# A change to a kernel

A Trainium2 kernel in raw Bass. Each change is traced through the code before it is run; then its result is given, and at the end why.

## The inputs

From the reference program:

~~~python
kernel_name = 'mk_seq_preln_d1_jaxref_r8_7f64cf'
_drawn_inputs = setup_inputs
def setup_inputs(seed: int=0):
    np.random.seed(seed)
    _w = jnp.asarray
    def _L0_attn_setup():
        import jax, jax.numpy as jnp
        import numpy as np
        B, S, D, H = (2, 256, 256, 16)
        HD = D // H
        def _alibi_slopes(num_heads):
            ratio = 2.0 ** (-8.0 / num_heads)
            return ratio ** jnp.arange(1, num_heads + 1, dtype=jnp.float32)
        key = jax.random.key(seed)
        ks = jax.random.split(key, 9)
        sd = 1.0 / np.sqrt(D)
        inp = {'x': jax.random.normal(ks[0], (B, S, D), dtype=jnp.float32)}
        for i, name in enumerate(['Wq', 'Wk', 'Wv', 'Wo']):
            inp[name] = jax.random.normal(ks[1 + i], (D, D), dtype=jnp.float32) * sd
        for i, name in enumerate(['bq', 'bk', 'bv', 'bo']):
            inp[name] = jax.random.normal(ks[5 + i], (D,), dtype=jnp.float32) * 0.02
        return inp
    _L0_attn_in = _L0_attn_setup()
    def _L0_ffn_setup():
        import jax, jax.numpy as jnp
        import numpy as np
        EPS = 1e-08
        def _quantize(w):
            gamma = jnp.mean(jnp.abs(w))
            return jnp.clip(jnp.round(w / (gamma + EPS)), -1.0, 1.0)
        def _bitlinear(x, w):
            return jnp.matmul(x, _quantize(w).T)
        key = jax.random.key(seed)
        k1, k2, k3, k4 = jax.random.split(key, 4)
        d, h = (256, 704)
        x = jax.random.normal(k1, (4, 256, d), dtype=jnp.float32)
        w1 = jax.random.normal(k2, (h, d), dtype=jnp.float32)
        w2 = jax.random.normal(k3, (h, d), dtype=jnp.float32)
        w3 = jax.random.normal(k4, (d, h), dtype=jnp.float32)
        return {'x': x, 'w1': w1, 'w2': w2, 'w3': w3}
    _L0_ffn_in = _L0_ffn_setup()
    _d = {'L0_attn_x': _L0_attn_in['x'], 'L0_attn_Wq': _L0_attn_in['Wq'], 'L0_attn_bq': _L0_attn_in['bq'], 'L0_attn_Wk': _L0_attn_in['Wk'], 'L0_attn_bk': _L0_attn_in['bk'], 'L0_attn_Wv': _L0_attn_in['Wv'], 'L0_attn_bv': _L0_attn_in['bv'], 'L0_attn_Wo': _L0_attn_in['Wo'], 'L0_attn_bo': _L0_attn_in['bo'], 'L0_ffn_w1': _L0_ffn_in['w1'], 'L0_ffn_w2': _L0_ffn_in['w2'], 'L0_ffn_w3': _L0_ffn_in['w3']}
    _x0 = _d['L0_attn_x']
    _d['L0_attn_x'] = jax.random.normal(jax.random.fold_in(jax.random.key(seed), 1), (1, 2048, 256), dtype=_x0.dtype)
    del _x0
    return _d
def setup_inputs(seed=0):
    import zlib
    import numpy as np
    out = dict(_drawn_inputs(seed))
    spreads = {}
    factors = {'L0_attn_bq': 6.572, 'L0_attn_bk': 8.0}
    for name, (base, spread) in spreads.items():
        noise = np.random.default_rng([zlib.crc32(name.encode()), seed]).standard_normal(out[name].shape)
        drawn = base * np.exp(spread * noise) if base else spread * noise
        out[name] = jnp.asarray(drawn.astype(out[name].dtype))
    for name, factor in factors.items():
        out[name] = (out[name] * factor).astype(out[name].dtype)
    return out
~~~

## The kernel

This version passes the check below. Parts that the changes do not touch are left out, as marked.

~~~python
import concourse.bass as bass
from concourse import mybir
from contextlib import ExitStack
def preln_layer(nc, x, Wq, bq, Wk, bk, Wv, bv, Wo, bo, w1, w2, w3, alibi, out):
    F32, F32R, BF16 = mybir.dt.float32, mybir.dt.float32r, mybir.dt.bfloat16
    ALU = mybir.AluOpType
    ACT = mybir.ActivationFunctionType
    AX = mybir.AxisListType
    _, T, D = x.shape
    FH = w1.shape[0]
    H = 16
    HD = D // H
    P = 128
    CH = 512
    NCH = T // CH
    TPC = CH // P
    G = 4
    NHG = H // G
    KT = D // P
    GM = NHG // KT
    FT = (FH + P - 1) // P
    FROWS = [min(P, FH - i * P) for i in range(FT)]
    HALF = CH // 2
    EPS = 1e-5
    QEPS = 1e-8
    NEG = -3.0e38
    VW = HD + 1
    R_HALF = 2 * HD
    R_ALIBI = R_HALF
    R_END = P
    R_MAX = R_END - 2
    SHIFT = -32.0
    KSLOTS, QSLOTS, PSLOTS, KPOOL = 7, 3, 11, 5
    SBANKS, RING, SIDE_AFTER = 3, 4, 1
    K_DMAS, Q_DMAS, PART_DMAS, FIRST = 3, 2, 2, 4
    units = [(c, hg) for c in range(NCH) for hg in range(NHG)]
    NU = len(units)
    n_steps = [TPC * (c + 1) for c, _ in units]
    first_step = [sum(n_steps[:u]) for u in range(NU + 1)]
    NS = first_step[NU]
    phase0 = [first_step[c * NHG] for c in range(NCH)] + [NS]
    steps = [(u, j) for u in range(NU) for j in range(n_steps[u])]
    on_diag = [j >= TPC * units[u][0] for u, j in steps]
    diag_before = [sum(on_diag[:s]) for s in range(NS + 1)]
    piece0 = [sum(units[v][0] + 1 for v in range(u)) for u in range(NU + 1)]
    pieces = [(u, i) for u in range(NU) for i in range(units[u][0] + 1)]
    def n_turns(u):
        return G * TPC * (units[u][0] + 1)
    def turn_of(u, k):
        return k // (G * TPC), k // TPC % G, k % TPC
    def swap_step(u):
        v = u - 1
        return first_step[u] - (3 if n_steps[v] > TPC else 2)
    LOADS_AT, TURNS_AT = [None, 2, 6, 6], 8
    def turns_start(u):
        s0 = swap_step(u - 1) if u >= 2 else 0
        c, hg = units[u]
        return max(s0, phase0[c - 1] + TURNS_AT) if hg == 0 and c >= 1 else s0
    def pre_groups(c):
        return ([("xT", c, k) for k in range(KT)] + [(w, c, m) for m in range(KT) for w in "kq"]
                + [("v", c, i) for i in range(TPC // 2)])
    weight_groups = [("w", i, k) for i in range(3) for k in range(2)]
    def post_groups(c):
        up = [[("up", c, h, m) for m in range(FT)] for h in range(2)]
        if c == NCH - 1:
            return ([("wo", c, 0), ("wo", c, 1), ("x2T", c, 0)] + up[0][:2] + [("x2T", c, 1)] + up[0][2:]
                    + up[1][:2] + [("down", c, 0)] + up[1][2:] + [("down", c, 1)])
        return ([("wo", c, 0), ("wo", c, 1), None, None, None, ("x2T", c, 0)] + up[0]
                + [("x2T", c, 1), ("down", c, 0)] + up[1] + [None, ("down", c, 1)])
    POST_AT, NORM_AT = [None, 10, 22, 41], [None, 8, 19, 39]
    late = [("up", NCH - 2, 1, FT - 2), ("up", NCH - 2, 1, FT - 1), ("down", NCH - 2, 1)]
    side = [None] * NS
    for c in range(NCH):
        lst = pre_groups(c + 1) if c + 1 < NCH else []
        if c == 0:
            lst = [None, lst[6], lst[7], ("gamma",), None, lst[4], None, lst[5], None, None]
        lst = lst + (weight_groups if c == 0 else [None] * (POST_AT[c] - len(lst)) + post_groups(c - 1))
        for i, g in enumerate(lst):
            if g and g not in late:
                side[phase0[c] + i] = g
    LN_AT = {0: 12, 1: 27, 2: -9, 3: -9}
    TERN_STEPS, EARLY_TURNS = range(4, 10), [3, 2, 2, 2, 2]
    SIDE_COST = {"xT": (0.9, 0), "k": (1.7, 0), "q": (1.7, 0), "v": (1.7, 0.6), "w": (0.4, 0), "wo": (1.7, 1.4), "gamma": (0.4, 0.3),
                 "x2T": (0.4, 0.6), "up": (0.9, 0.4), "down": (2.6, 0.6)}
    STEP_COST = 1.0, 1.7
    def turn_weight(u, k):
        i, h, t = turn_of(u, k)
        return 0.16 + 0.44 * (1 if i < units[u][0] else (t + 1) / TPC)
    def vector_room(s):
        c, ph = units[steps[s][0]][0], s - phase0[units[steps[s][0]][0]]
        cost = SIDE_COST.get(side[s] and side[s][0], (0, 0))
        u, j = steps[s]
        live = min(1, 1 - (j - TPC * c) / TPC)
# ... lines 94 to 98 left out
        if c >= 1 and ph == 5:
            room -= 0.3
        return max(room, 0.3)
    step_turns = [[] for _ in range(NS)]
    step_swap = [None] * NS
    for u in range(1, NU):
        a, b = turns_start(u), swap_step(u)
        room = [vector_room(s) for s in range(a, b)]
        weight = [turn_weight(u, k) for k in range(n_turns(u))]
        s, done = a, 0.0
        for k in range(n_turns(u)):
            while (done + weight[k] / 2) / sum(weight) > sum(room[:s - a + 1]) / sum(room):
                s += 1
            step_turns[s].append((u, k))
            done += weight[k]
        step_swap[b] = u
    def swap_after(s, h):
        if h == 0 and s and step_swap[s - 1] and n_steps[step_swap[s - 1] - 1] > TPC:
            return step_swap[s - 1]
        if h == G - 1 and step_swap[s] and n_steps[step_swap[s] - 1] == TPC:
            return step_swap[s]
        return None
    def turns_after(s, h):
        t = step_turns[s]
        return t[(len(t) * h + G - 1) // G:(len(t) * (h + 1) + G - 1) // G]
    head_first = pre_groups(0)[:-1]
    V01, XT, K10, Q10 = pre_groups(0)[-1], pre_groups(1)[:KT], ("k", 1, 0), ("q", 1, 0)
    head_between = {3: (V01, 0), 5: (V01, 1), 6: (XT[0], None), 7: (XT[1], None), 10: (K10, 0), 12: (K10, 1), 15: (Q10, 0)}
    head_groups = head_first + [V01, *XT, K10, Q10]
    head_splits = [g for g in head_first if g[0] in "kq"]
    HEAD_BANKS = [0, 1, 2, 3, 0, 1, 2, 3, 0, 1, 2, 1]
    WARM_UP = 30
    post = post_groups(NCH - 1)
    tail_groups = [("ctxT",), late[0], ("ctxB",), late[1], *post[0:2], late[2], *post[2:]]
    order = head_groups + [g for g in side if g] + tail_groups
    number = {g: i for i, g in enumerate(order)}
    READS_LAST = {"gamma": "v", "ctxT": "v", "ctxB": "a", "xT": "a", "k": "a", "q": "a", "v": "v", "w": "a", "wo": "v",
                  "x2T": "v", "up": "v", "down": "v"}
    def reads_last(g):
        return "v" if g in head_splits else READS_LAST[g[0]]
    NHEAD, NTAIL0 = len(head_groups), len(order) - len(tail_groups)
    in_s_bank, prev_user, emptied = [], [], []
    last = {}
    for i, g in enumerate(order):
        b = HEAD_BANKS[i] if i < NHEAD else (i - NTAIL0) % (1 + SBANKS) if i >= NTAIL0 else 0
        in_s_bank.append(b)
        prev_user.append(last.get(b) if b else None)
        last[b] = i
        e = reads_last(g)
        emptied.append((e, 1 + sum(reads_last(q) == e for q in order[:i])))
    def ring_groups(groups):
        return [("side", *g) for g in groups if in_s_bank[number[g]] == 0]
    ring_use = ring_groups(head_first)
    for k in range(n_turns(0)):
        ring_use += [("turn", 0, k)]
        ring_use += ring_groups([head_between[k][0]] if k in head_between and not head_between[k][1] else [])
    ring_use += [("swap", 0)]
    for s in range(NS):
        for h in range(G):
            ring_use += [("turn", *use) for use in turns_after(s, h)]
            if h == SIDE_AFTER and side[s]:
                ring_use += [("side", *side[s])]
            ring_use += [("swap", swap_after(s, h))] if swap_after(s, h) else []
    ring_use += ring_groups(tail_groups)
    use_no = {x: i for i, x in enumerate(ring_use)}
    turns_to, ready_to = [0], [0]
    for use in ring_use:
        turns_to.append(turns_to[-1] + (use[0] == "turn"))
        ready_to.append(ready_to[-1] + (use[0] != "side"))
    splits = [g for g in order if g[0] in "kq"]
    split_no = {g: i for i, g in enumerate(splits)}
    halves = [g for g in order if g[0] in ("x2T", "up")]
    half_no = {g: i for i, g in enumerate(halves)}
    ups = [g for g in order if g[0] == "up"]
    up_no = {g: i for i, g in enumerate(ups)}
    parts = nc.dram_tensor("parts", (2, NCH, NHG, HD, 2, G, CH), F32, kind="Internal").ap()
    alibi_parts = nc.dram_tensor("alibi_parts", (2, H, T), F32, kind="Internal").ap()
    rden_dram = nc.dram_tensor("rden_dram", (NCH, H, CH), F32, kind="Internal").ap()
    ctx_dram = nc.dram_tensor("ctx_dram", (NCH, NHG, G, 32, CH), F32, kind="Internal").ap()
    es = ExitStack()
    with es:
        def sb(name, shape, dt=F32):
            return es.enter_context(nc.sbuf_tensor(name, shape, dt))
        def sem(name):
            return es.enter_context(nc.semaphore(name))
        kst = sb("kst", [P, KSLOTS, G, CH], F32R)
        qst = sb("qst", [P, QSLOTS, G, CH], F32R)
        probs = sb("probs", [P, PSLOTS, CH])
        vals = sb("vals", [P, T // P, H, VW])
        xin = sb("xin", [P, TPC, D])
        xnT = sb("xnT", [P, KT, CH])
        wq_s, wk_s, wv_s, wo_s = (sb(n, [P, KT, D]) for n in ("wq_s", "wk_s", "wv_s", "wo_s"))
        w1T, w2T = sb("w1T", [P, KT, FH], F32R), sb("w2T", [P, KT, FH], F32R)
        w3T = sb("w3T", [P, FT, D], F32R)
        qk_f = sb("qk_f", [P, CH])
        qk_hl = sb("qk_hl", [P, 2, 2, CH])
        hl_2 = probs[:, 7:11, :].rearrange("p (i a) n -> p i a n", i=2)
        w_raw = [qk_hl[:, 1, i, :].rearrange("p (k n) -> p k n", k=KT) for i in range(2)]
        ctx_raw = sb("ctx_raw", [P, CH])
        work = sb("work", [P, 5120])
        ctx_c = work[:, 0:1024].rearrange("p (m n) -> p m n", m=KT)
        den_c = work[:, 1024:2048].rearrange("p (m n) -> p m n", m=KT)
        xn2 = work[:, 1024:2048].rearrange("p (t n) -> p t n", t=TPC)
        x1 = work[:, 2048:3072].rearrange("p (t n) -> p t n", t=TPC)
        ctx_n = qk_f[:, :].rearrange("p (t n) -> p t n", t=TPC)
        th = work[:, 3072:3584].rearrange("p (i n) -> p i n", i=2)
        hid = work[:, 3584:4096].rearrange("p (i n) -> p i n", i=2)
        fin = work[:, 4608:5120].rearrange("p (t n) -> p t n", t=2)
        w_at = [0, KT * FH + FT * D]
        w_abs = work[:, KT * FH:w_at[1]]
        ones = ctx_raw[:, 0:P]
# ... lines 210 to 241 left out
        pS = es.enter_context(nc.psum_tensor("pS", [P, SBANKS, CH], F32))
        pO = es.enter_context(nc.psum_tensor("pO", [P, CH], F32))
        pM = es.enter_context(nc.psum_tensor("pM", [P, RING, CH], F32))
        def x1_of(c):
            return x1 if c < NCH - 1 else xin[:, :, :]
# ... lines 247 to 249 left out
        def x2T_of(g):
            return x2T_last if g[1:3] == (NCH - 1, 1) else x2T[:, :, :, :]
        def hT_of(g):
            return hT_last if g[1:3] == (NCH - 1, 1) else hT[:, :, :, :]
        def hi_lo(i):
            return hl_2[:, i % 2, :, :] if i in (2, 3) else qk_hl[:, i % 2, :, :]
        def bank(g):
            b = in_s_bank[number[g]]
            return pM[:, use_no[("side", *g)] % RING, :] if b == 0 else pS[:, b - 1, :]
        x_in = sem("x_in")
        wqk_in = sem("wqk_in")
# ... lines 261 to 317 left out
        def diag(u, j):
            return max(0, j - TPC * units[u][0]) * P
        def max_bank(x):
            return pM[:, use_no[x] % RING, :]
        def need_ring_bank(eng, x):
            i = use_no[x] - RING
            if i >= 0 and ring_use[i][0] == "turn":
                eng.wait_ge(max_free, turns_to[i + 1])
            elif i >= 0 and ring_use[i][0] == "swap":
                eng.wait_ge(mT_ok, ring_use[i][1] + 1)
            elif i >= 0:
                need_empty(eng, ring_use[i][1:])
        def k_loads(n):
            return 16 * (K_DMAS * (n // KSLOTS + 1) + (FIRST - K_DMAS + 1 if n % KSLOTS == 0 else 0))
        def q_loads(v):
            return 16 * (Q_DMAS * (v // QSLOTS + 1) + (FIRST - Q_DMAS if v % QSLOTS == 0 else 0))
        def den_rows(c):
            return P if c < NCH - 1 else P - P // NHG
        def need_split(eng, g):
            if g in head_splits:
                need_empty(eng, g)
            else:
                eng.wait_ge(split_ok, split_no[g] - len(head_splits) + 1)
        def need_side(eng, g):
            eng.wait_ge(side_ready, number[g] + 1)
        def need_empty(eng, g):
            e, n = emptied[number[g]]
            eng.wait_ge(side_a if e == "a" else side_v, n)
        @block.sync
        def _(sp):
            def load_x(c):
                if c >= 1:
                    need_side(sp, ("xT", c - 1, KT - 1))
                sp.dma_start(xin[:, :, :], x[0, c * CH:(c + 1) * CH, :].rearrange("(t p) d -> p t d", p=P))\
                    .then_inc(x_in, 16)
            def load_x1(c):
                if c == 0:
                    need_side(sp, weight_groups[-1])
                elif c < NCH - 1:
                    need_empty(sp, ("down", c - 1, 1))
                else:
                    need_side(sp, ("xT", c, KT - 1))
                sp.dma_start(x1_of(c), x[0, c * CH:(c + 1) * CH, :].rearrange("(t p) d -> p t d", p=P))\
                    .then_inc(x1_in if c < NCH - 1 else xlast_in, 16)
            def store_parts(g):
                i = split_no[g]
                w = 0 if g[0] == "q" else 1
                need_split(sp, g)
                for part in range(2):
                    sp.dma_start(parts[w, g[1], g[2] * GM:(g[2] + 1) * GM, :, part, :, :], hi_lo(i)[:, part, :])\
                        .then_inc(parts_out[i % 2], 16)
            def parts_there(w, c, hg):
                i = split_no[(w, c, hg * G * HD // P)]
                sp.wait_ge(parts_out[i % 2], PART_DMAS * 16 * (i // 2 + 1))
            def part_rows(w, c, hg):
                return parts[w, c, hg, :, :, :, :]
            def load_k(n):
# ... lines 375 to 379 left out
                if n < KPOOL:
                    sp.wait_ge(k_rows, n + 1)
                elif n < KSLOTS:
                    sp.wait_ge(k_rows_v, n - KPOOL + 1)
                hg = units[v][1]
# ... lines 385 to 389 left out
            def load_q(v):
                c, hg = units[v]
                parts_there("q", c, hg)
                if v >= QSLOTS:
                    sp.wait_ge(scores_ready, G * first_step[v - QSLOTS + 1])
                if v < QSLOTS:
                    sp.wait_ge(q_rows, v + 1)
                for a in range(2):
                    src = part_rows(0, c, hg)[:, a:a + 1, :, :].rearrange("d a h n -> d a (h n)")
                    sp.dma_start(qst[a * P // 2:a * P // 2 + R_HALF, v % QSLOTS, :, :].bitcast(F32),
                                 src.to_broadcast([HD, 2, G * CH])).then_inc(q_in[v % QSLOTS], 16)
# ... lines 401 to 414 left out
            def alibi_rows(n):
                v, i = pieces[n]
                hg = units[v][1]
                sp.dma_start(kst[R_ALIBI:R_ALIBI + 2, n % KSLOTS, :, :].bitcast(F32),
                             alibi_parts[:, hg * G:(hg + 1) * G, i * CH:(i + 1) * CH])\
                    .then_inc(k_in[n % KSLOTS], 16)
            def load_m(v):
                sp.wait_ge(mT_ok, v + 1)
                sp.dma_start(qst[R_MAX:R_MAX + 2, v % QSLOTS, :, :].bitcast(F32).rearrange("a h (t n) -> a (h t) n", n=P),
                             mT[:, :]).then_inc(m_in, 16)
            def store_ctx(u):
                sp.wait_ge(ctx_saved, u + 1)
                c, hg = units[u]
                sp.dma_start(ctx_dram[c, hg, :, :, :].rearrange("h r n -> (h r) n"), ctx_raw[:, :])\
                    .then_inc(ctx_out, 16)
            def ctx_rows(c, m):
                return P if c < NCH - 1 or m < KT - 1 else P - G * HD
            def load_ctx(c):
                sp.wait_ge(ctx_out, 16 * (NHG * (c + 1) - (c == NCH - 1)))
                need_side(sp, ("wo", c - 1, 1) if c >= 1 else weight_groups[-1])
                by_head = ctx_dram[c, :, :, :, :].rearrange("g h r n -> (g h) r n")
                n = den_rows(c)
                sp.dma_start(dens[0:n, :], by_head[0:n * H // P, HD, :].rearrange("h (i n) -> h i n", i=P // H))\
                    .then_inc(den_in, 16)
                for m in range(KT):
                    r, h0 = ctx_rows(c, m), m * P // HD
                    sp.dma_start(ctx_c[0:r, m, :], by_head[h0:h0 + r // HD, 0:HD, :])\
                        .then_inc(ctx_in, 16)
# ... lines 443 to 454 left out
            def store_out(c, h):
                need_empty(sp, ("down", c, h))
                t0 = c * CH + h * HALF
                sp.dma_start(out[0, t0:t0 + HALF, :].rearrange("(t p) d -> p t d", p=P), fin)\
                    .then_inc(out_done, 16)
            def load_raw(i, w):
                full = (FT - 1) * P
                sp.dma_start(w_rows[i][:, 0:FT - 1, :], w[0:full, :].rearrange("(t p) n -> p t n", p=P))\
                    .then_inc(raw_in[i], 16)
                sp.dma_start(w_rows[i][0:FH - full, FT - 1, :], w[full:FH, :]).then_inc(raw_in[i], 16)
# ... lines 465 to 523 left out
            for s, (u, j) in enumerate(steps):
                c, hg = units[u]
                ph = s - phase0[c]
                g = side[s - 1] if s else None
                if g and g[0] in "kq":
                    store_parts(g)
# ... lines 530 to 557 left out
        def _(pool):
            chain = [0]
            def link(ins):
                chain[0] += 1
                ins.then_inc(pself, 1)
                pool.wait_ge(pself, chain[0])
            def norm_ctx(c):
                pool.wait_ge(ctx_in, 16 * 2 * KT * (c + 1))
                for m in range(KT):
                    n = P if c < NCH - 1 or m < KT - 1 else P - G * HD
                    nc.gpsimd.tensor_tensor(ctx_c[0:n, m, :], ctx_c[0:n, m, :], den_c[0:n, m, :], ALU.mult)\
                        .then_inc(ctx_ok, 1)
                    pool.wait_ge(ctx_ok, KT * c + m + 1)
# ... lines 571 to 581 left out
            def power(n, t0=0, t1=TPC):
                pool.wait_ge(var_ok, n)
                nc.gpsimd.tensor_tensor(rstd[:, t0:t1], ve[:, t0:t1], mhalf[:, t0:t1], ALU.pow).then_inc(rstd_ok, 1)
                pool.wait_ge(rstd_ok, n)
            def key_rows(n):
                nc.gpsimd.memset(kst[:, n, :, :].bitcast(F32), 1.0).then_inc(k_rows, 1)
                pool.wait_ge(k_rows, n + 1)
            def query_zeros(n):
                link(nc.gpsimd.memset(qst[:, n, :, :].bitcast(F32), 0.0))
            def query_ones(n):
                nc.gpsimd.memset(qst[R_ALIBI:R_ALIBI + 2, n, :, :].bitcast(F32), 1.0).then_inc(q_rows, 1)
                pool.wait_ge(q_rows, n + 1)
# ... lines 594 to 606 left out
            def add_bo(c):
                if c == 0:
                    pool.wait_ge(wo_in, 32)
                if c < NCH - 1:
                    pool.wait_ge(x1_in, 16 * (c + 1))
                else:
                    pool.wait_ge(xlast_in, 16)
                for t in range(TPC):
                    ins = nc.gpsimd.tensor_tensor(x1_of(c)[:, t, :], x1_of(c)[:, t, :], bo_b[:, :], ALU.add)
                    ins.then_inc(xb_ok, 1)
                    pool.wait_ge(xb_ok, TPC * c + t + 1)
            def split_hidden(g):
                i, m, rows = up_no[g], g[3], FROWS[g[3]]
                need_empty(pool, g)
                if m == 0 and i >= FT:
                    need_side(pool, ("down", ups[i - 1][1], ups[i - 1][2]))
                nc.gpsimd.tensor_copy(hT_of(g)[0:rows, 0, m, :], hid[0:rows, i % 2, :]).then_inc(hi_ok, 1)
                pool.wait_ge(hi_ok, i + 1)
                nc.gpsimd.tensor_tensor(hT_of(g)[0:rows, 1, m, :], hid[0:rows, i % 2, :],
                                        hT_of(g)[0:rows, 0, m, :].bitcast(F32), ALU.subtract).then_inc(lo_ok, 1)
                pool.wait_ge(lo_ok, i + 1)
            def clear_future(s, h):
                u, j = steps[s]
                n, q0 = G * s + h, diag(u, j)
                pool.wait_ge(probs_ready, n + 1)
                block = probs[:, n % PSLOTS, q0:q0 + P]
                nc.gpsimd.affine_select(out=block, in_=block, compare_op=ALU.is_ge, fill=0.0, base=0,
                                        pattern=[[1, P]], channel_multiplier=-1).then_inc(causal_ok, 1)
            def split_lo(g):
                i = split_no[g]
                need_empty(pool, g)
                hi, lo = qk_hl[:, i % 2, 0, :], qk_hl[:, i % 2, 1, :]
                nc.gpsimd.tensor_tensor(lo.bitcast(F32R), qk_f[:, :], hi, ALU.subtract).then_inc(split_ok, 1)
                need_split(pool, g)
# ... lines 641 to 651 left out
            for s, (u, j) in enumerate(steps):
                c = units[u][0]
                ph = s - phase0[c]
                g = side[s]
                if on_diag[s]:
                    for h in range(G):
# ... lines 658 to 679 left out
        def _(act):
            def side_op(g):
                kind = g[0]
                if kind == "xT":
                    need_side(act, g)
                    if g[1] >= 1:
                        need_side(act, ("v", g[1] - 1, 1))
                    nc.scalar.activation(xnT[:, g[2], :], bank(g), ACT.Copy).then_inc(side_a, 1)
                elif kind in "kq":
                    need_side(act, g)
                    i = split_no[g]
                    if i >= 4:
                        act.wait_ge(parts_out[i % 2], PART_DMAS * 16 * (i // 2 if i >= 6 else 1))
                    if i in (4, 5):
                        act.wait_ge(k_in[0] if i == 4 else q_in[0], k_loads(0) if i == 4 else q_loads(0))
                    b = (bias_k if kind == "k" else bias_q)[:, g[2]:g[2] + 1]
                    if g not in head_splits:
                        if i > len(head_splits):
                            need_split(act, splits[i - 1])
                        nc.scalar.activation(qk_f[:, :], bank(g), ACT.Identity, bias=b)
                    nc.scalar.activation(hi_lo(i)[:, 0, :].bitcast(F32R), bank(g), ACT.Identity, bias=b)\
                        .then_inc(head_hi if g in head_splits else side_a, 1)
                elif kind == "w":
                    need_side(act, g)
                    wb = bank(g).bitcast(BF16)
                    if g[1] < 2:
                        outs = [((w1T, w2T)[g[1]][:, g[2], :], wb[:, 0:FH])]
                    else:
                        src = wb[:, 0:3 * D].rearrange("p (t n) -> p t n", t=3)
                        full = 3 - g[2]
                        outs = [(w3T[:, 3 * g[2]:3 * g[2] + full, :], src[:, 0:full, :])]
                        if full < 3:
                            r = FROWS[FT - 1]
                            outs.append((w3T[0:r, FT - 1, :], src[0:r, 2, :]))
                    for dst, src in outs:
                        ins = nc.scalar.activation(dst, src, ACT.Identity, bias=minus1[0:dst.shape[0], :])
                    ins.then_inc(side_a, 1)
                elif kind == "ctxB":
                    need_side(act, g)
                    act.wait_ge(ctx_ok, KT * NCH)
                    nc.scalar.activation(ctx_c[P - G * HD:P, KT - 1, :], bank(g)[P - G * HD:P, :], ACT.Copy)\
                        .then_inc(side_a, 1)
                elif kind == "x2T":
                    need_side(act, g)
                    if g[1] < NCH - 1 and g[2] + g[1] >= 1 or g[1] == NCH - 1 and g[2] == 0:
                        need_side(act, ("up", g[1] - 1 + g[2], 1 - g[2], FT - 1))
                    nc.scalar.activation(x2T_of(g)[:, 0, :, :], bank(g).rearrange("p (k n) -> p k n", k=KT), ACT.Copy)\
                        .then_inc(half_a, 1)
                elif kind == "up":
                    i, rows = up_no[g], FROWS[g[3]]
                    need_side(act, g)
                    if i >= 2:
                        need_empty(act, ups[i - 2])
                    nc.scalar.activation(th[0:rows, i % 2, :], bank(g)[0:rows, 0:HALF], ACT.Tanh, scale=0.5)\
                        .then_inc(half_a, 1)
            def exps(s, h):
                u, j = steps[s]
                n = G * s + h
                q0 = diag(u, j)
                act.wait_ge(scores_ready, n + 1)
                if n >= PSLOTS:
                    act.wait_ge(pv_done, n - PSLOTS + 1)
                nc.scalar.activation(probs[:, n % PSLOTS, q0:CH], pS[:, n % SBANKS, q0:CH], ACT.Exp)\
                    .then_inc(probs_ready, 1)
            def save_ctx(u):
                act.wait_ge(pv_done, G * first_step[u + 1])
                if u >= 1:
                    act.wait_ge(ctx_out, 16 * u)
                nc.scalar.activation(ctx_raw[:, :], pO[:, :], ACT.Copy).then_inc(ctx_saved, 1)
            def size_of_weights(i):
                act.wait_ge(wsum_ok, i + 1)
                act.wait_ge(raw_in[i], 32)
                wr = w_rows[i].rearrange("p t n -> p (t n)")
                nc.scalar.activation(w_abs[:, 0:wr.shape[1]], wr, ACT.Abs, accum_out=wsum[:, i:i + 1])\
                    .then_inc(wsum_ok, 1)
            act.wait_ge(wqk_in, 32)
            for dst, src, scale in ((wk_s, w_raw[0], 1.0), (wq_s, w_raw[1], HD ** -0.5)):
                nc.scalar.activation(dst[:, :, :].rearrange("p k (m d h) -> p (k m) d h", m=NHG, d=HD),
                                     src.rearrange("p k (m h d) -> p (k m) d h", m=NHG, d=HD), ACT.Copy, scale=scale)\
                    .then_inc(w_by_dim, 1)
            for g in head_first[:KT]:
                side_op(g)
            act.wait_ge(bias_in, 16 * 2 * NHG)
            nc.scalar.mul(bias_q[:, :], bq_raw[:, :], HD ** -0.5).then_inc(wsum_ok, 1)
            act.wait_ge(wsum_ok, 1)
            for g in head_first[KT:KT + len(head_splits)]:
                side_op(g)
            size_of_weights(0)
            for g in (*XT, K10, Q10):
                side_op(g)
            for i in range(2):
                act.wait_ge(parts_out[i], PART_DMAS * 16 * 2)
            for s, (u, j) in enumerate(steps):
                for h in range(G):
                    exps(s, h)
                    if h == SIDE_AFTER and side[s]:
                        side_op(side[s])
                if j == 0 and u >= 1:
                    save_ctx(u - 1)
                if s in (1, 2):
                    size_of_weights(s)
            save_ctx(NU - 1)
            for g in tail_groups:
                side_op(g)
        @block.tensor
        def _(pe):
            def side_group(g, piece=None):
                kind = g[0]
                own = range(2) if piece is None else [piece]
                if piece == 1:
                    pass
                elif in_s_bank[number[g]] == 0:
                    need_ring_bank(pe, ("side", *g))
                elif prev_user[number[g]] is not None:
                    need_empty(pe, order[prev_user[number[g]]])
                w = bank(g)
                if kind == "xT":
                    if g[1] >= 1:
                        pe.wait_ge(xn_ok, g[1])
                    for t in range(TPC):
                        if g[1] == 0:
                            pe.wait_ge(xn0_ok, t + 1)
                        ins = pe.transpose(w[:, t * P:(t + 1) * P], xin[:, t, g[2] * P:(g[2] + 1) * P], ident[:, :])
                elif kind in "kq":
                    need_empty(pe, ("xT", g[1], KT - 1))
                    if g[1:] == (0, 0):
                        pe.wait_ge(w_by_dim, 1 if kind == "k" else 2)
                    for k in own:
                        ins = pe.matmul(w, (wk_s if kind == "k" else wq_s)[:, k, g[2] * P:(g[2] + 1) * P],
                                        xnT[:, k, :], start=k == 0, stop=k == KT - 1)
                elif kind == "v":
                    if g[1:] == (0, 0):
                        pe.wait_ge(w_in, 32)
                    for i in own:
                        t = 2 * g[2] + i
                        for k in range(KT):
                            ins = pe.matmul(w[:, i * D:(i + 1) * D], xnT[:, k, t * P:(t + 1) * P], wv_s[:, k, :],
                                            start=k == 0, stop=k == KT - 1)
                elif kind == "gamma":
                    pe.wait_ge(wsum_ok, 4)
                    ins = pe.matmul(w[:, 0:3], ones, wsum[:, 0:3], start=True, stop=True)
                elif kind == "w":
                    wb = w.bitcast(BF16)
                    if g[1] == 0 or g[1] == 1:
                        pe.wait_ge(tern_ok, 3)
                        for t, r in enumerate(FROWS):
                            ins = pe.transpose(wb[:, t * P:t * P + r], tern_v[g[1]][0:r, t, g[2] * P:(g[2] + 1) * P],
                                               identb[0:r, 0:r])
                    else:
                        for i in range(3):
                            f = 3 * g[2] + i
                            r = FROWS[f]
                            for m in range(KT):
                                ins = pe.transpose(wb[0:r, i * D + m * P:i * D + (m + 1) * P],
                                                   tern_v[2][:, m, f * P:f * P + r], identb[:, :])
                elif kind == "ctxT":
                    pe.wait_ge(ctx_saved, NU)
                    for t in range(TPC):
                        ins = pe.transpose(w[:, t * P:(t + 1) * P], ctx_raw[:, t * P:(t + 1) * P], ident[:, :])
                elif kind == "ctxB":
                    need_empty(pe, ("ctxT",))
                    for t in range(TPC):
                        ins = pe.transpose(w[:, t * P:(t + 1) * P], ctx_n[:, t, :], ident[:, :])
                elif kind == "wo":
                    pe.wait_ge(ctx_ok, KT * (g[1] + 1))
                    if g[1:] == (0, 0):
                        pe.wait_ge(wo_in, 32)
                    if g[1] == NCH - 1:
                        need_empty(pe, ("ctxB",))
                    for i in range(2):
                        t = 2 * g[2] + i
                        for m in range(KT):
                            ins = pe.matmul(w[:, i * D:(i + 1) * D], ctx_c[:, m, t * P:(t + 1) * P], wo_s[:, m, :],
                                            start=m == 0, stop=m == KT - 1)
                elif kind == "x2T":
                    pe.wait_ge(xn2_ok, g[1] + 1 + (g[2] if g[1] == NCH - 1 else 0))
                    for k in range(KT):
                        for i in range(2):
                            ins = pe.transpose(w[:, k * HALF + i * P:k * HALF + (i + 1) * P],
                                               xn2[:, 2 * g[2] + i, k * P:(k + 1) * P], ident[:, :])
                elif kind == "up":
                    need_empty(pe, ("x2T", g[1], g[2]))
                    m, r = g[3], FROWS[g[3]]
                    for i, wT in enumerate((w1T, w2T)):
                        for k in range(KT):
                            for part in range(2):
                                ins = pe.matmul(w[0:r, i * HALF:(i + 1) * HALF], wT[:, k, m * P:m * P + r],
                                                x2T_of(g)[:, part, k, :], start=k == 0 and part == 0,
                                                stop=k == KT - 1 and part == 1)
                elif kind == "down":
                    for f, i in [(f, i) for i in range(2) for f in range(FT - 1)] + [(FT - 1, i) for i in range(2)]:
                        if i == 0:
                            pe.wait_ge(lo_ok, up_no[("up", g[1], g[2], f)] + 1)
                        for part in range(2):
                            ins = pe.matmul(w[:, i * D:(i + 1) * D], hT_of(g)[:, part, f, i * P:(i + 1) * P],
                                            w3T[:, f, :], start=f == 0 and part == 0 and i == 0,
                                            stop=f == FT - 1 and part == 1 and i == 1)
                if piece != 0:
                    ins.then_inc(side_ready, 1)
            def max_turn(u, k):
                i, h, t = turn_of(u, k)
                c = units[u][0]
                if k == 0:
                    pe.wait_ge(q_in[u % QSLOTS], q_loads(u))
                n = piece0[u] + i
                if h == 0 and t == 0:
                    pe.wait_ge(k_in[n % KSLOTS], k_loads(n))
                x = ("turn", u, k)
                need_ring_bank(pe, x)
                N = CH if i < c else (t + 1) * P
                pe.matmul(max_bank(x)[:, 0:N], qst[0:R_MAX, u % QSLOTS, h, t * P:(t + 1) * P],
                          kst[0:R_MAX, n % KSLOTS, h, 0:N], start=True, stop=True).then_inc(max_ready, 1)
            def swap_max(u):
                x = ("swap", u)
                need_ring_bank(pe, x)
                pe.wait_ge(nm_ok, u + 1)
                pe.transpose(max_bank(x)[0:2 * G * TPC, 0:P], nm_hl[:, :, :].rearrange("p a k -> p (a k)"), ident[:, :])\
                    .then_inc(max_ready, 1)
            def scores(s, h):
                u, j = steps[s]
                n = G * s + h
                if n >= SBANKS:
                    pe.wait_ge(probs_ready, n - SBANKS + 1)
                if j == 0 and h == 0:
                    pe.wait_ge(m_in, 16 * (u + 1))
                q0 = diag(u, j)
                sl = (piece0[u] + j // TPC) % KSLOTS
                b = j % TPC * P
                pe.matmul(pS[:, n % SBANKS, q0:CH], kst[0:R_END, sl, h, b:b + P],
                          qst[0:R_END, u % QSLOTS, h, q0:CH], start=True, stop=True).then_inc(scores_ready, 1)
            def weighted(s):
                u, j = steps[s]
                q0 = diag(u, j)
                if j == 0 and u >= 1:
                    pe.wait_ge(ctx_saved, u)
                for h in range(G):
                    if on_diag[s]:
                        pe.wait_ge(causal_ok, G * diag_before[s] + h + 1)
                    else:
                        pe.wait_ge(probs_ready, G * s + h + 1)
                    pe.matmul(pO[32 * h:32 * h + VW, q0:CH], vals[:, j, units[u][1] * G + h, :],
                              probs[:, (G * s + h) % PSLOTS, q0:CH], start=j == 0, stop=j == n_steps[u] - 1)\
                        .then_inc(pv_done, 1)
            pe.wait_ge(ident_ok, 1)
            for _ in range(WARM_UP):
                pe.transpose(pM[:, 0, 0:P], ident[:, :], ident[:, :])
            for g in head_first:
                side_group(g)
            pe.wait_ge(const_ok, 1)
            for k in range(n_turns(0)):
                max_turn(0, k)
                if k in head_between:
                    side_group(*head_between[k])
            swap_max(0)
            side_group(Q10, 1)
            pe.wait_ge(rows_ok, 1)
            for s, (u, j) in enumerate(steps):
                early = EARLY_TURNS[u] if j == 0 and u <= NHG else 0
                for h in range(early):
                    for use in turns_after(s, h):
                        max_turn(*use)
                if s == 0:
                    for g in head_groups:
                        if in_s_bank[number[g]] > 0:
                            need_empty(pe, g)
                for h in range(G):
                    scores(s, h)
                    for use in turns_after(s, h) if h >= early else ():
                        max_turn(*use)
                    if h == SIDE_AFTER and side[s]:
                        side_group(side[s])
                    if h == 2 and s and s % 2 == 0:
                        weighted(s - 2)
                        weighted(s - 1)
                    if swap_after(s, h):
                        swap_max(swap_after(s, h))
            weighted(NS - 2)
            weighted(NS - 1)
            pe.wait_ge(probs_ready, G * NS)
            for g in tail_groups:
                side_group(g)
        @block.vector
        def _(dve):
            chain = [0]
            def link(ins):
                chain[0] += 1
                ins.then_inc(vself, 1)
                dve.wait_ge(vself, chain[0])
            def variances(src, t0, t1):
                for t in range(t0, t1):
                    ins = nc.vector.bn_stats(st[:, t, :], src[:, t, :])
                link(ins)
                means(t0, t1)
            def means(t0, t1):
                for t in range(t0, t1):
                    ins = nc.vector.bn_aggr(mv[:, t, :], st[:, t, :])
                link(ins)
            def var_eps(t0=0, t1=TPC):
                nc.vector.tensor_scalar(ve[:, t0:t1], mv[:, t0:t1, 1], EPS, None, ALU.add).then_inc(var_ok, 1)
            def scale_row(dst, src, t):
                return nc.vector.tensor_scalar(dst[:, t, :], src[:, t, :], mv[:, t, 0:1], rstd[:, t:t + 1],
                                               ALU.subtract, ALU.mult)
            def normalise(dst, src, n, t0=0, t1=TPC, each=None):
                dve.wait_ge(rstd_ok, n)
                for t in range(t0, t1):
                    ins = scale_row(dst, src, t)
                    if each is not None:
                        ins.then_inc(each, 1)
                return ins
            def split_head(g):
                i = split_no[g]
                dve.wait_ge(head_hi, i + 1)
                b = (bias_k if g[0] == "k" else bias_q)[:, g[2]:g[2] + 1]
                nc.vector.scalar_tensor_tensor(out=hi_lo(i)[:, 1, :].bitcast(F32R), in0=bank(g), scalar=b,
                                               in1=hi_lo(i)[:, 0, :], op0=ALU.add, op1=ALU.subtract)\
                    .then_inc(side_v, 1)
            def side_op(g):
                kind = g[0]
                if kind == "v":
                    need_side(dve, g)
# ... lines 1000 to 1004 left out
                    ins.then_inc(side_v, 1)
                elif kind == "wo":
                    need_side(dve, g)
                    if g[2] == 0:
# ... lines 1009 to 1015 left out
                    if g[1] == NCH - 1:
                        var_eps(t0, t0 + 2)
                    elif g[2] == 1:
                        var_eps()
                elif kind == "gamma":
                    need_side(dve, g)
                    for i, half in ((0, 0.5), (1, -0.5)):
# ... lines 1023 to 1025 left out
                    need_empty(dve, g)
                elif kind == "ctxT":
                    need_side(dve, g)
                    src = bank(g).rearrange("p (x r) -> p x r", r=32)
# ... lines 1030 to 1035 left out
                    ins.then_inc(side_v, 1)
                elif kind == "x2T":
                    dve.wait_ge(half_a, half_no[g] + 1)
                    nc.vector.tensor_tensor(x2T_of(g)[:, 1, :, :], bank(g).rearrange("p (k n) -> p k n", k=KT),
                                            x2T_of(g)[:, 0, :, :].bitcast(F32), ALU.subtract).then_inc(side_v, 1)
                elif kind == "up":
                    i, m, rows = up_no[g], g[3], FROWS[g[3]]
                    dve.wait_ge(half_a, half_no[g] + 1)
                    if i >= 2:
                        dve.wait_ge(lo_ok, i - 1)
                    nc.vector.scalar_tensor_tensor(out=hid[0:rows, i % 2, :], in0=th[0:rows, i % 2, :], scalar=1.0,
                                                   in1=bank(g)[0:rows, HALF:CH], op0=ALU.add, op1=ALU.mult)\
                        .then_inc(side_v, 1)
                elif kind == "down":
                    need_side(dve, g)
                    n = 2 * g[1] + g[2]
# ... lines 1052 to 1068 left out
            def max_turn(u, k):
                i, h, t = turn_of(u, k)
                x = ("turn", u, k)
                bank = max_bank(x)
                if k == 0 and u >= 2:
                    dve.wait_ge(nm_ok, u - 1)
                dve.wait_ge(max_ready, ready_to[use_no[x] + 1])
                dst = pm[:, u % 2, h * TPC + t, i:i + 1]
                if i < units[u][0]:
                    nc.vector.tensor_reduce(dst, bank, AX.X, ALU.max).then_inc(max_free, 1)
                else:
                    sc = bank[:, 0:(t + 1) * P]
                    nc.vector.tensor_tensor_reduce(out=sc, in0=sc, in1=mask[:, CH - (t + 1) * P:CH], scale=1.0,
                                                   scalar=NEG, op0=ALU.add, op1=ALU.max, accum_out=dst)\
                        .then_inc(max_free, 1)
            def negate(u):
                dve.wait_ge(max_free, turns_to[use_no[("turn", u, n_turns(u) - 1)] + 1])
                if u >= 1:
                    dve.wait_ge(max_ready, ready_to[use_no[("swap", u - 1)] + 1])
                link(nc.vector.tensor_reduce(nm[:, :], pm[:, u % 2, :, 0:units[u][0] + 1], AX.X, ALU.max, negate=True))
                link(nc.vector.tensor_scalar(nm_hl[:, 0, :].bitcast(F32R), nm[:, :], SHIFT, None, ALU.add))
                nc.vector.scalar_tensor_tensor(out=nm_hl[:, 1, :].bitcast(F32R), in0=nm[:, :], scalar=SHIFT,
                                               in1=nm_hl[:, 0, :], op0=ALU.add, op1=ALU.subtract).then_inc(nm_ok, 1)
            def split_max(u):
                x = ("swap", u)
                dve.wait_ge(max_ready, ready_to[use_no[x] + 1])
                if u >= 1:
                    dve.wait_ge(m_in, 16 * u)
                nc.vector.tensor_copy(mT[:, :], max_bank(x)[0:2 * G * TPC, 0:P]).then_inc(mT_ok, 1)
            def invert(c):
                dve.wait_ge(den_in, 16 * (c + 1))
                n = den_rows(c)
                nc.vector.reciprocal(dens[0:n, :], dens[0:n, :]).then_inc(rden_ok, 1)
            for n in range(KPOOL, KSLOTS):
                nc.vector.memset(kst[:, n, :, :].bitcast(F32), 1.0).then_inc(k_rows_v, 1)
            dve.wait_ge(x_in, 16)
            variances(xin, 0, TPC)
            var_eps()
            normalise(xin, xin, 1, each=xn0_ok)
            dve.wait_ge(al_in, 16)
            nc.vector.tensor_copy(al[:, 1, :].bitcast(F32R), al[:, 0, :]).then_inc(al_ok, 1)
            dve.wait_ge(al_ok, 1)
            nc.vector.tensor_tensor(al[:, 2, :].bitcast(F32R), al[:, 0, :], al[:, 1, :], ALU.subtract)\
                .then_inc(al_ok, 1)
            nc.vector.memset(pO[:, :], 0.0)
            nc.vector.memset(vals[:, 0:T // P // 2, :, HD:VW], 1.0).then_inc(rows_ok, 1)
            split_head(("k", 0, 0))
            split_head(("q", 0, 0))
            need_side(dve, ("xT", 0, KT - 1))
            dve.wait_ge(x_in, 32)
            variances(xin, 0, TPC)
            var_eps()
            split_head(("k", 0, 1))
            split_head(("q", 0, 1))
            normalise(xin, xin, 2).then_inc(xn_ok, 1)
            dve.wait_ge(w_in, 32)
            side_op(("v", 0, 0))
            dve.wait_ge(const_ok, 1)
            for k in range(n_turns(0)):
                max_turn(0, k)
            negate(0)
            split_max(0)
            side_op(V01)
            rstds = 2
            for s, (u, j) in enumerate(steps):
                c = units[u][0]
                ph = s - phase0[c]
                for h in range(G):
                    for use in turns_after(s, h):
                        max_turn(*use)
                    if h == SIDE_AFTER and side[s]:
                        side_op(side[s])
                    if swap_after(s, h):
                        split_max(swap_after(s, h))
                    if c >= 1 and ph == POST_AT[c] + 3:
                        if h == 0:
                            rstds += 1
                            dve.wait_ge(rstd_ok, rstds)
                        ins = scale_row(xn2, x1, h)
                        if h == TPC - 1:
                            ins.then_inc(xn2_ok, 1)
                    if ph == LN_AT[c]:
                        if h == 0:
                            dve.wait_ge(x_in, 16 * (c + 3))
                        ins = nc.vector.bn_stats(st[:, h, :], xin[:, h, :])
                        if h == TPC - 1:
                            link(ins)
                    if ph == LN_AT[c] + 2:
                        if h == 0:
                            rstds += 1
                            dve.wait_ge(rstd_ok, rstds)
                        ins = scale_row(xin, xin, h)
                        if h == TPC - 1:
                            ins.then_inc(xn_ok, 1)
                if s in TERN_STEPS:
                    n, second = divmod(s - TERN_STEPS[0], 2)
                    i = (2, 0, 1)[n]
                    if not second:
                        if n == 1:
                            dve.wait_ge(tern_ok, 1)
                        nc.vector.tensor_scalar(tern_v[i], w_rows[i], thr[:, 0, i:i + 1], None, ALU.is_gt)\
                            .then_inc(gt_ok, 1)
                    else:
                        dve.wait_ge(gt_ok, n + 1)
                        nc.vector.scalar_tensor_tensor(out=tern_v[i], in0=w_rows[i], scalar=thr[:, 1, i:i + 1],
                                                       in1=tern_v[i], op0=ALU.is_ge, op1=ALU.add).then_inc(tern_ok, 1)
                if s == TERN_STEPS[-1] + 1:
                    dve.wait_ge(tern_ok, 3)
                    nc.vector.memset(vals[:, T // P // 2:T // P, :, HD:VW], 1.0).then_inc(gt_ok, 1)
                if ph == 5 and c >= 1:
                    invert(c - 1)
                if ph == LN_AT[c]:
                    means(0, TPC)
                    var_eps()
                if u == NU - 1 and j == 5:
                    invert(c)
                if u == NU - 1 and j == 6:
                    link(nc.vector.memset(ctx_n[:, :, 0:P - G * HD], 0.0))
                if s + 1 < NS and step_swap[s + 1]:
                    negate(step_swap[s + 1])
            for g in tail_groups:
                side_op(g)
                if g in (("wo", NCH - 1, 0), ("x2T", NCH - 1, 0)):
                    h = int(g[0] == "x2T")
                    rstds += 1
# ... lines 1194 to 1196 left out
_INS = ["L0_attn_x", "L0_attn_Wq", "L0_attn_bq", "L0_attn_Wk", "L0_attn_bk", "L0_attn_Wv", "L0_attn_bv",
        "L0_attn_Wo", "L0_attn_bo", "L0_ffn_w1", "L0_ffn_w2", "L0_ffn_w3"]
def _alibi_table(heads, tokens):
    import numpy as np
    ratio = np.float32(2.0 ** (-8.0 / heads))
    slopes = ratio ** np.arange(1, heads + 1, dtype=np.float32)
    distances = np.arange(1 - tokens, 1, dtype=np.float32)
    return (slopes[:, None] * distances[None, :]).astype(np.float32).reshape(128, -1)
def kernel(**inputs):
# ... lines 1206 to 1211 left out
    for name in _INS:
        a = _np.ascontiguousarray(inputs[name])
        arrays[f"in_{name}"] = a
        args.append(nc.dram_tensor(f"in_{name}", a.shape, _mybir.dt.from_np(a.dtype), kind="ExternalInput").ap())
    table = _alibi_table(16, inputs["L0_attn_x"].shape[1])
    arrays["alibi"] = table
    args.append(nc.dram_tensor("alibi", table.shape, _mybir.dt.float32, kind="ExternalInput").ap())
    shape = inputs["L0_attn_x"].shape
    args.append(nc.dram_tensor("out_0", shape, _mybir.dt.float32, kind="ExternalOutput").ap())
# ... lines 1221 to 1224 left out
~~~

## The check

Each version is built for the chip and then run in the instruction-level simulator with its race detector on. The run must end, and the outputs must be finite and agree with the reference within bounds. A version can fail by a data race, a semaphore race, a deadlock, NaN or inf, wrong values, a read of memory that it has not written, or a refusal by the build. The simulator fills memory that was never written with NaN and refuses most reads of bytes that still belong to an earlier tile.

## Change 1, to the kernel above

~~~diff
--- before.py
+++ after.py
@@ -31,7 +31,7 @@
     R_MAX = R_END - 2
     SHIFT = -32.0
     KSLOTS, QSLOTS, PSLOTS, KPOOL = 7, 3, 11, 5
-    SBANKS, RING, SIDE_AFTER = 3, 4, 1
+    SBANKS, RING, SIDE_AFTER, SIDE_FIRST = 3, 4, 2, 0
     K_DMAS, Q_DMAS, PART_DMAS, FIRST = 3, 2, 2, 4
     units = [(c, hg) for c in range(NCH) for hg in range(NHG)]
     NU = len(units)
@@ -146,6 +146,8 @@
         last[b] = i
         e = reads_last(g)
         emptied.append((e, 1 + sum(reads_last(q) == e for q in order[:i])))
+    def in_pieces(g):
+        return g[0] in ("k", "q", "v", "wo")
     def ring_groups(groups):
         return [("side", *g) for g in groups if in_s_bank[number[g]] == 0]
     ring_use = ring_groups(head_first)
@@ -156,7 +158,7 @@
     for s in range(NS):
         for h in range(G):
             ring_use += [("turn", *use) for use in turns_after(s, h)]
-            if h == SIDE_AFTER and side[s]:
+            if side[s] and h == (SIDE_FIRST if in_pieces(side[s]) else SIDE_AFTER):
                 ring_use += [("side", *side[s])]
             ring_use += [("swap", swap_after(s, h))] if swap_after(s, h) else []
     ring_use += ring_groups(tail_groups)
@@ -846,7 +848,7 @@
                         pe.wait_ge(wo_in, 32)
                     if g[1] == NCH - 1:
                         need_empty(pe, ("ctxB",))
-                    for i in range(2):
+                    for i in own:
                         t = 2 * g[2] + i
                         for m in range(KT):
                             ins = pe.matmul(w[:, i * D:(i + 1) * D], ctx_c[:, m, t * P:(t + 1) * P], wo_s[:, m, :],
@@ -946,7 +948,10 @@
                     scores(s, h)
                     for use in turns_after(s, h) if h >= early else ():
                         max_turn(*use)
-                    if h == SIDE_AFTER and side[s]:
+                    if side[s] and in_pieces(side[s]):
+                        if h in (SIDE_FIRST, SIDE_AFTER):
+                            side_group(side[s], int(h == SIDE_AFTER))
+                    elif h == SIDE_AFTER and side[s]:
                         side_group(side[s])
                     if h == 2 and s and s % 2 == 0:
                         weighted(s - 2)
~~~

### Trace

1. The hunks in order.
- Constants: `SIDE_AFTER` goes from 1 to 2, and `SIDE_FIRST` = 0 is new. `SIDE_AFTER` is also read by ACT and DVE, so their `side_op` moves to h = 2.
- `in_pieces(g)` is new: true for kinds k, q, v, wo.
- `ring_use` construction: a piece kind takes its place in the pM ring after the turns of h = 0. Other kinds take it after the turns of h = 2. This changes `use_no`, `turns_to`, `ready_to` and the pM bank of the uses that change place.
- PE kind "wo": `for i in own` replaces `range(2)`.
- PE main loop: piece kinds are issued as piece 0 at h = 0 and piece 1 at h = 2, both after that h's turns. Others are issued whole at h = 2.

2. Is the split arithmetic right inside one group? For k/q, piece 0 runs k = 0 with `start=k == 0`, and piece 1 runs k = 1 with `stop=k == KT - 1`. Both write `bank(g)`, a fixed pM slot. For v and wo, piece i writes columns i*256..i*256+255, each with its own start. Piece 1's start clears the bank's written bits but not the data, as the Trainium skill's PSUM page states, and piece 0's columns are already complete. Scores go to pS and turns go to other pM slots while the group is open. The arithmetic holds as long as no ring use reaches the same slot between the pieces.

3. Who signals? `if piece != 0: ins.then_inc(side_ready, 1)`, so one increment comes per group, at piece 1, and `number` order is kept. `piece == 1` skips the bank wait, and piece 0 takes it through `need_ring_bank(pe, ("side", *g))`. The tail calls have piece None, so `own` is range(2) and the wo group there is whole. The count closes.

4. Does the DVE order match the new ring? Turns wait on `ready_to[use_no[x] + 1]`, which counts only turns and swaps. PE issues those in the same relative order as the list. For a non-piece kind, the list has turns of h = 2, then side, then swap, and PE does the same. For a piece kind, the side's place is where piece 0 is issued. Counts agree.

5. What happens to ring uses between piece 0 and piece 1? PE order in a step with a piece kind: turns h = 0, piece 0, `swap_after(s, 0)` if any, scores and turns h = 1, scores and turns h = 2, piece 1. Let the side have ring index i. Uses i+1, i+2, ... are the swap, if any, and the turns of h = 1 and h = 2. With `RING` = 4, use i+4 has the side as predecessor, and `need_ring_bank` ends in `need_empty(eng, ring_use[i][1:])`. That emptying needs ACT or DVE `side_op`, which begins with `need_side`, satisfied only by piece 1. So four or more uses between the pieces make PE wait on its own later instruction. The old code issued the whole group before any later turn, so that wait never pointed forward.

6. How many turns fall at h = 1 and h = 2? `turns_after` slices from ceil(L/4) to ceil(3L/4), L being `len(step_turns[s])`.
L = 4: 1..3, 2 turns. L = 5: 2..4, 2 turns. L = 6: 2..5, 3 turns. L = 7: 2..6, 4 turns. L = 8: 2..6, 4 turns. L = 9: 3..7, 4 turns.
The threshold without a swap is therefore L = 7.

7. Which steps have large L and a piece kind? Take unit 1: c = 0, `n_turns(1)` = 4*4*1 = 16. `turns_start(1)` = 0 and `swap_step(1)` = first_step[1] - 2 = 4 - 2 = 2, since n_steps[0] = 4 = TPC. All 16 turns sit in steps 0 and 1. For c = 0 the list begins `[None, lst[6], lst[7], ("gamma",), ...]`, and `pre_groups(1)` is xT, xT, k, q, k, q, v, v. So side[1] = ("v", 1, 0), a piece kind.

8. What is L at step 1? The weights per head are 0.27, 0.38, 0.49, 0.60, sum 1.74, and 6.96 for 16 turns. Let f be step 0's share of the room. Turn 8 has its midpoint at 3.48 + 0.135 = 3.615, turn 9 at 3.94. Step 0 takes at most 9 turns while f is below 0.566, leaving L of at least 7 at step 1. The body of `vector_room` is partly left out, so f is not exact. The visible inputs are live = 1 at step 0 with no side cost, and live = 0.75 at step 1 with v cost (1.7, 0.6). If the first cost lengthens the step and the second is taken off, with step time 1.0 + 1.7*live, the rooms are 2.7 and 2.275 + 1.7 - 0.6 = 3.375. Then f = 0.44, limit 3.09: turn 6 has midpoint 2.64, turn 7 has 3.18. Step 0 gets 7 and L = 9. If only the 0.6 counted, f = 0.62, step 0 would get 10 and L = 6, just under the threshold. The 1.7 is in the table for some use, and an added part of about 0.4 already suffices.

9. Following L = 9 (8 and 7 behave alike): piece 0 of ("v", 1, 0) at ring index i after the h = 0 turns. `early` is 0, because j = 1. At h = 1 and h = 2 four turns go out, i+1 to i+4. The fourth calls `need_empty(pe, ("v", 1, 0))`, a wait on `side_v`. DVE reaches at most `need_side(dve, ("v", 1, 0))` at its h = 2 or an earlier turn wait. `side_ready` stays one short, because piece 1 comes after that turn in PE's in-order queue. Nothing else increments this count: the circle is closed.

10. Other places. Step 2, ("v", 1, 1): unit 2's 16 turns cover steps 2 to 5, about 4 each, so step 2 needs a lopsided share to reach 7. Steps 5 and 7 (k, q) likewise see about 4 to 6. Steps 10 to 13 carry 32 turns, 8 each on average, but side there is kind "w", issued whole at h = 2, so no gap opens. In chunk 1, pieces at 18 to 23 see 32 turns over 7 steps, about 5 on average, and a swap at h = 0 adds one use: 3 for L = 5, 4 for L = 7. In chunks 2 and 3, the pre and wo steps see about 4. Step 1 is the densest step with a piece kind.

11. Could a race be met earlier? xT groups are still whole, and `need_side(act, ("v", g[1] - 1, 1))` waits for piece 1 of v. `store_parts` still follows `need_split`. The moved reads of xnT and ctx_c remain behind `need_empty(xT)` and `ctx_ok`. No unordered access shows.

12. Weighing: the fault is PE waiting at step 1 for its own unfinished group. It holds on every schedule once L is at least 7, with the remaining doubt resting on the left-out lines of `vector_room`. It would come very early, before any output. The forecast is a hang.

Verdict before the run: it deadlocks (chance of passing: 13 in 100).

### Result

The version deadlocked.

~~~text
DeadlockException: Deadlock detected!
simulate(): machine quiescent with 33 timeline(s) still parked — deadlock:
  core 0 I-134: parked on SemWait { wait: SyncWait { sync_type: semaphore, id: 153, ant_name: Some("mT_ok"), wait_mode: sem_ge_imm, wait_value: Some(2), wait_reg: None }, receive_overhead_ns: 0 }
  core 0 I-1513: parked on SemWait { wait: SyncWait { sync_type: semaphore, id: 154, ant_name: Some("scores_ready"), wait_mode: sem_ge_imm, wait_value: Some(8), wait_reg: None }, receive_overhead_ns: 8 }
  core 0 I-3889: parked on SemWait { wait: SyncWait { sync_type: semaphore, id: 133, ant_name: Some("side_v"), wait_mode: sem_ge_imm, wait_value: Some(7), wait_reg: None }, receive_overhead_ns: 29 }
[cut]
~~~

## Trying a fix

Step 9 found it. PE's `side_v` >= 7 is `need_empty(pe, ("v", 1, 0))`; ACT's `scores_ready` >= 8 is step 1's h = 3. The list is cut. `SIDE_AFTER` = 2 also puts DVE's emptying behind that turn, so moving piece 1 alone is not enough.

~~~diff
--- before.py
+++ after.py
@@ -32,5 +32,5 @@
     SHIFT = -32.0
     KSLOTS, QSLOTS, PSLOTS, KPOOL = 7, 3, 11, 5
-    SBANKS, RING, SIDE_AFTER, SIDE_FIRST = 3, 4, 2, 0
+    SBANKS, RING, SIDE_AFTER, SIDE_FIRST = 3, 4, 1, 0
     K_DMAS, Q_DMAS, PART_DMAS, FIRST = 3, 2, 2, 4
     units = [(c, hg) for c in range(NCH) for hg in range(NHG)]
~~~

The two pieces stay split, now over h = 0 and h = 1. Only the turns of h = 1 and a possible swap lie between them, at most three uses for L up to 10, and DVE empties the group before its h = 2 turns. PE had already passed h = 1 of step 1 in the failed run. The remaining risk is the earlier `ctx_ok` wait of "wo", which depends on left-out Pool lines. A pass is likely. Chance of passing: 87 in 100.

The patched version passed the check.

The pass confirms that keeping both pieces within h = 0 and h = 1 ends the circle; the patched version was not run on a chip. The patch cures the fault: PE issues piece 1, and DVE or ACT reach `side_op`, before the turns of h = 2. It gives up one head of spacing and the later place of the whole groups. A swap with eleven turns in such a step would still fill the ring.

## Why change 1 failed

The rule comes from the code: `need_ring_bank` makes ring use i+4 wait until side use i is emptied, and piece 1 is what signals that group. Before the change these lines were safe because PE issued and signalled the group whole before any later ring use.

A chip would likely hang too (not run): the Trainium skill's page on debugging hangs lists unsatisfiable semaphore waits as a cause, and its TensorE page states that matmuls start in program order.

The trace in hindsight. Right, and by the real cause: steps 5 to 9 decided it. One slip, in step 10: "3 for L = 5, 4 for L = 7". With a swap between the pieces, L = 5 gives 2 + 1 = 3 but L = 7 gives 4 + 1 = 5; four is reached at L = 6. The same step's "at 18 to 23 see 32 turns over 7 steps" holds for 18 to 20; unit 6 spreads its 32 turns over steps 21 to 28, eight steps.

Step 8 rested on left-out lines of `vector_room`. The stop with `scores_ready` short of 8 and `side_v` short of 7 settles that doubt: step 1 held at least seven turns.

To carry over. When work that fills one ring slot and signals once is split into pieces on an in-order PE queue (here a "v" group, whose two pieces are separate accumulations), count the ring uses issued between the first piece and the signalling piece; if they reach the ring depth, PE waits on its own later instruction.
